# A change to a kernel

A Trainium2 kernel in raw Bass. Each change is traced through the code before it is run; then its result is given, and at the end why.

## The inputs

From the reference program:

~~~python
kernel_name = 'mk_vit_tower_d1_tok_img2048_r4_2ebb69'
~~~

The reference program's inputs, by name, type and shape:

~~~text
x: float32 [4, 1, 128, 128]
L0_tok_blocks: float32 [512, 64]
L0_attn_w_qkv: float32 [1536, 512]
L0_attn_w_proj: float32 [512, 512]
L0_attn_b_proj: float32 [512]
L0_ffn_up_weight: float32 [2048, 512]
L0_ffn_down_weight: float32 [512, 2048]
L0_ffn_up_scale: float32 [2048]
L0_ffn_down_scale: float32 [512]
L0_ffn_output_scale: float32 [1]
~~~

## The kernel

This version passes the check below. Parts that the changes do not touch are left out, as marked.

~~~python
import concourse.bass as bass
from concourse import mybir
from contextlib import ExitStack
P = 128
B, HW, K8 = 4, 128, 8
L = (HW // K8) ** 2
TOK = B * L
PIX = K8 * K8
C = 512
HD = 32
HID = 2048
CT = C // P
TT = TOK // P
TPB = L // P
ST = HID // P
CH = 4 * P
TPC = CH // P
NH = P // HD
G1 = P + NH
BIAS, ONE = 64, 96
XW = ONE + 2
HALF = 0.5
WARM = 5
LN_EPS = 1e-5
ATT_EPS = 1e-15
def vit_tower(nc, uf_t, uf_tok, blocks, blocks_t, w_qkv, w_proj, b_proj, w_up, w_down, up_scale, down_scale,
              out_scale, out):
    f32, f32r = mybir.dt.float32, mybir.dt.float32r
    ALU = mybir.AluOpType
    ACT = mybir.ActivationFunctionType
    with ExitStack() as ctx:
        def sb(name, shape, dt=f32):
            return ctx.enter_context(nc.sbuf_tensor(name, shape, dt))
        def early(*specs):
            with ExitStack() as short:
                return [short.enter_context(nc.sbuf_tensor(n, s, d)) for n, s, d in specs]
        def sem(name):
            return ctx.enter_context(nc.semaphore(name))
        w_sb, uf_raw = early(("w_sb", [P, CT, 3 * C], f32), ("uf_raw", [P, TOK], f32))
        up_raw = sb("up_raw", [P, CT, HID])
        k_hi, k_lo, bt, ba, bc = early(("k_hi", [P, 4, C], f32r), ("k_lo", [P, 4, C], f32r), ("bt", [P, C], f32),
                                            ("ba", [P, CT, P], f32), ("bc", [P, CT, P], f32))
        k_again, g_hi, g_lo, blk, uft, sq_junk = early(
            ("k_again", [P, 2, 4, C], f32), ("g_hi", [P, 2, C], f32r), ("g_lo", [P, 2, C], f32r),
            ("blk", [P, CT, PIX], f32), ("uft", [P, TT, PIX], f32), ("sq_junk", [P, TT, PIX], f32))
        _, _, kq_full = early(("k_too", [P, 2, 4, C], f32), ("g_too", [P, 4, C], f32), ("kq_full", [P, 2, C], f32))
        dn_raw = sb("dn_raw", [P, ST, C])
        q0_hi, q0_lo = early(("q0_hi", [P, CT, CH], f32r), ("q0_lo", [P, CT, CH], f32r))
        x2t1_hi, x2t1_lo = sb("x2t1_hi", [P, CT, CH], f32r), sb("x2t1_lo", [P, CT, CH], f32r)
        ha, hb = early(("ha", [P, C], f32r), ("hb", [P, C], f32r))
        q1_hi, q1_lo = sb("q1_hi", [P, CT, CH], f32r), sb("q1_lo", [P, CT, CH], f32r)
        x2t0_hi, x2t0_lo = sb("x2t0_hi", [P, CT, CH], f32r), sb("x2t0_lo", [P, CT, CH], f32r)
        u1, u2, ma, mb, xa, xa_hi, xa_lo = early(
            ("u1", [P, TOK], f32r), ("u2", [P, TOK], f32r), ("ma", [P, 2 * C], f32r), ("mb", [P, 2 * C], f32r),
            ("xa", [P, TT, XW], f32), ("xa_hi", [P, TT, XW], f32r), ("xa_lo", [P, TT, XW], f32r))
        x2 = sb("x2", [P, 2, C])
        up_sgn, dn_sgn = sb("up_sgn", [P, 2, CT, P], f32r), sb("dn_sgn", [P, 2, C], f32r)
        hid, hid_hi, hid_lo = sb("hid", [P, 2, CH]), sb("hid_hi", [P, 2, CH], f32r), sb("hid_lo", [P, 2, CH], f32r)
        scaled = sb("scaled", [P, 2, C])
        (wp_raw,) = early(("wp_raw", [P, CT, C], f32))
        att, at_hi = sb("att", [P, 2, C]), sb("at_hi", [P, 2, CT, P], f32r)
        wp_hi, wp_lo = sb("wp_hi", [P, CT, C], f32r), sb("wp_lo", [P, CT, C], f32r)
        at_lo = sb("at_lo", [P, 2, CT, P], f32r)
        h_sb = sb("h_sb", [P, TT, C])
        v_hi, v_lo = sb("v_hi", [P, CT, G1], f32r), sb("v_lo", [P, CT, G1], f32r)
        vk = sb("vk", [P, CT, G1])
        vk_hi, vk_lo = sb("vk_hi", [P, 2, CT, G1], f32r), sb("vk_lo", [P, 2, CT, G1], f32r)
        (bp_b,) = early(("bp_b", [P, C], f32))
        ds_b = sb("ds_b", [P, C])
        eps = sb("eps", [P, 1])
        t_copy = sb("t_copy", [P, 2, C])
        os_b = sb("os_b", [P, 1])
        us = sb("us", [P, ST])
        ident = sb("ident", [P, P])
        mean_w = sb("mean_w", [P, P])
        pick = sb("pick", [P, P])
        mask = sb("mask", [P, G1])
        sqb, sqa = sb("sqb", [P, CT]), sb("sqa", [P, TT])
        shift, sd0 = sb("shift", [P, 2]), sb("sd0", [P, 1])
        st1, mv1 = sb("st1", [P, TT, 6]), sb("mv1", [P, TT, 2])
        ve1, sd1, y1, t1, rs1, rr1, es1 = (sb(n, [P, TT]) for n in ("ve1", "sd1", "y1", "t1", "rs1", "rr1", "es1"))
        st2, mv2 = sb("st2", [P, TT, 6]), sb("mv2", [P, TT, 2])
        sd2, y2, t2, rs2 = (sb(n, [P, TT]) for n in ("sd2", "y2", "t2", "rs2"))
        den, rden = sb("den", [P, 2, CT, NH]), sb("rden", [P, 2, CT, NH])
        ps = ctx.enter_context(nc.psum_tensor("ps", [P, 8, C], f32))
        ld_blk, ld_bt, ld_sq, ld_uf, ld_uft = sem("ld_blk"), sem("ld_bt"), sem("ld_sq"), sem("ld_uf"), sem("ld_uft")
        ld_w = [sem(f"ld_w{i}") for i in range(6)]
        ld_wp, ld_bp, ld_os, ld_ds = sem("ld_wp"), sem("ld_bp"), sem("ld_os"), sem("ld_ds")
        ld_up = [sem(f"ld_up{i}") for i in range(4)]
        ld_dn = [sem(f"ld_dn{i}") for i in range(4)]
        st_out = sem("st_out")
        ba_zero, shift_set, meanw_set, pick_0, pick_1, pick_set, ident_0, ident_set = (
            sem("ba_zero"), sem("shift_set"), sem("meanw_set"), sem("pick_0"), sem("pick_1"), sem("pick_set"), sem("ident_0"),
            sem("ident_set"))
        mask_0, mask_set, v_zero, v_one, mb_zero, hb_zero, xa_zero, u2_zero, u2_set, ds_done = (
            sem("mask_0"), sem("mask_set"), sem("v_zero"), sem("v_one"), sem("mb_zero"), sem("hb_zero"),
            sem("xa_zero"), sem("u2_zero"), sem("u2_set"), sem("ds_done"))
        sqb_done, ba_done, ba_sq, mean_done, bc_done = (
            sem("sqb_done"), sem("ba_done"), sem("ba_sq"), sem("mean_done"), sem("bc_done"))
        bt_done, hp_done, hp_hi, hp_lo, hp_dup = (
            sem("bt_done"), sem("hp_done"), sem("hp_hi"), sem("hp_lo"), sem("hp_dup"))
        u1_hi, u2_hi, u1_lo, sqa_done = sem("u1_hi"), sem("u2_hi"), sem("u1_lo"), sem("sqa_done")
        bt_mid, uft_mid = sem("bt_mid"), sem("uft_mid")
        h_done, h_out, h_stat, h_bias = sem("h_done"), sem("h_out"), sem("h_stat"), sem("h_bias")
        ve1_done, sd1_done, xa_done = sem("ve1_done"), sem("sd1_done"), sem("xa_done")
        m_done, m_hi, m_lo, m_dup, vh_done, vl_done = (
            sem("m_done"), sem("m_hi"), sem("m_lo"), sem("m_dup"), sem("vh_done"), sem("vl_done"))
        kq_done, kq_hi, kq_lo = sem("kq_done"), sem("kq_hi"), sem("kq_lo")
        kq_copy, kq_plo = sem("kq_copy"), sem("kq_plo")
        g_done, gh_done, gl_done = sem("g_done"), sem("gh_done"), sem("gl_done")
        vk_done, vk_full, vkh_done, vkl_done = sem("vk_done"), sem("vk_full"), sem("vkh_done"), sem("vkl_done")
        out_done, att_done = sem("out_done"), sem("att_done")
        t_done, th_done, tl_done = sem("t_done"), sem("th_done"), sem("tl_done")
        tc_done, tp_done, eps_set = sem("tc_done"), sem("tp_done"), sem("eps_set")
        wph_done, wpl_done = sem("wph_done"), sem("wpl_done")
        proj_done, h2_done, mv2_done, sd2_done, rs2_done, x2_done = (
            sem("proj_done"), sem("h2_done"), sem("mv2_done"), sem("sd2_done"), sem("rs2_done"), sem("x2_done"))
        upsgn_done, dnsgn_done, up_done, dn_done = sem("upsgn_done"), sem("dnsgn_done"), sem("up_done"), sem("dn_done")
        relu_done, hidh_done, hidl_done, acc_done, mul_done, fin_done = (
            sem("relu_done"), sem("hidh_done"), sem("hidl_done"), sem("acc_done"), sem("mul_done"), sem("fin_done"))
        fin_v = sem("fin_v")
        v_step = sem("v_step")
        order = [("kq", u) for u in range(4)] + [("M", 1), ("M", 2), ("kq", 4), ("kq", 5), ("G", 0), ("kq", 6), ("kq", 7),
                                                 ("G", 1), ("kq", 8), ("kq", 9), ("VK", 0), ("kq", 10), ("kq", 11), ("VK", 1)]
        order += [("kq", 12), ("out", 0), ("kq", 13), ("G", 2), ("out", 1), ("aT", 0), ("kq", 14),
                  ("kq", 15), ("G", 3), ("aT", 1), ("out", 2), ("VK", 2), ("out", 3), ("aT", 2), ("proj", 0),
                  ("VK", 3), ("ln", 0), ("proj", 1)]
        pe_order = order + [("aT", 3), ("proj", 2), ("xT", 0), ("out", 4), ("xT", 1), ("proj", 3), ("xT", 2),
                            ("early up", 0), ("out", 5), ("early up", 1), ("xT", 3)]
        order += [("ln", 1), ("aT", 3), ("xT", 0), ("proj", 2), ("ln", 2), ("xT", 1), ("proj", 3), ("ln", 3),
                  ("out", 4), ("xT", 2), ("xT", 3), ("out", 5)]
        shared = [key for key in order if key[0] in ("G", "aT", "xT")]
        side = [[], [("aT", 4)]]
        for i in range(TPC, TT):
            side += [[("proj", i)], [("out", i + 1)] * (TPC < i < TT - 1) + [("ln", i)], [], [("aT", i + 1)] * (i + 1 < TT),
                     [("xT", i)]]
        ffn = [("up", 0), ("up", 1)] + [(kind, s + (kind == "up") * 2) for s in range(10) for kind in ("down", "up")]
        for step, more in zip(ffn, side):
            order += [step] + more
            pe_order += [step] + more
        turns = {key: n for n, key in enumerate([key for key in order if key[0] in ("aT", "xT")])}
        by_pool = [("aT", 2), ("aT", 3)] + [("xT", i) for i in (0, 1, 2, 4, 5, 6)]
        by_vector = [key for key in turns if key not in by_pool]
        kq_bank = 3 * [0, 1, 2, 3] + [2, 3, 0, 1]
        def bank_of(kind, i):
            if (kind, i) in shared:
                return 4 + shared.index((kind, i)) % 2
            return 6 if kind == "aT" else 7
        def bank_read(key):
            if key[0] == "G":
                return gl_done, key[1] + 1
            return (tc_done, by_pool.index(key) + 1) if key in by_pool else low_half(key)
        def low_half(key):
            return (tp_done, by_pool.index(key) + 1) if key in by_pool else (tl_done, by_vector.index(key) + 1)
        acc_bank = [[2, 3, 4, 5], [6, 7, 2, 3]]
        g_cols = [slice(g * P, (g + 1) * P) for g in range(CT)]
        x2t = [(x2t0_hi, x2t0_lo), (x2t1_hi, x2t1_lo)]
        three = [(0, 0), (0, 1), (1, 0)]
        qs, vs, gs, vks, wps, ats, xas, ks = (((q0_hi, q0_lo), (q1_hi, q1_lo)), (v_hi, v_lo), (g_hi, g_lo),
                                              (vk_hi, vk_lo), (wp_hi, wp_lo), (at_hi, at_lo), (xa_hi, xa_lo),
                                              (k_hi, k_lo))
        def is_k(u):
            return u < 4 or 8 <= u < 12
        def k_tile(u):
            return u if u < 4 else u - 4
        def out_banks(i):
            return 2 if i == TPC else 2 * (i % 2) if i < TPC else 6
        def vk_banks(i):
            return 6 if i < B - 1 else 0
        def proj_bank(i):
            return 6 + i % 2 if i < TPC else 7
        def two_banks(first):
            return ps[:, first:first + 2, 0:2 * G1].rearrange("p a (g c) -> p a g c", g=2)
        def transposed(kind, i, part):
            if kind == "aT":
                return ats[part][:, i % 2]
            return x2t[i // TPC][part][:, :, (i % TPC) * P:(i % TPC + 1) * P]
        def sums_of(t):
            return scaled[:, t % 2, :] if t < TPC + 2 else att[:, t % 2, :]
        block = ctx.enter_context(nc.Block())
        @block.sync
        def _(sp):
            w_v = w_qkv.rearrange("(t p) c -> p t c", p=P)
            sp.dma_start(blk[:], blocks.rearrange("(t p) j -> p t j", p=P)).then_inc(ld_blk, 16)
            sp.dma_start(bt[PIX:P, :], blocks_t).then_inc(ld_sq, 16)
            sp.dma_start(bt[0:PIX, :], blocks_t).then_inc(ld_bt, 16)
            for i, col in enumerate((C, 0, 2 * C)):
                for half in range(2):
                    rows = slice(2 * half, 2 * half + 2)
                    sp.dma_start(w_sb[:, rows, col:col + C], w_v[:, rows, col:col + C]).then_inc(ld_w[2 * i + half], 16)
                    if i == 0 and half == 0:
                        sp.dma_start(uf_raw[0:PIX, :], uf_t).then_inc(ld_uf, 16)
                        sp.dma_start(uf_raw[PIX:P, :], uf_t).then_inc(ld_uf, 16)
                if i == 0:
                    sp.dma_start(uft[:], uf_tok).then_inc(ld_uft, 16)
            sp.dma_start(bp_b[:], b_proj.to_broadcast([P, C])).then_inc(ld_bp, 16)
            sp.dma_start(wp_raw[:], w_proj.rearrange("(t p) c -> p t c", p=P)).then_inc(ld_wp, 16)
            sp.dma_start(os_b[:], out_scale.to_broadcast([P, 1])).then_inc(ld_os, 16)
            sp.dma_start(us[:], up_scale).then_inc(ld_os, 16)
            sp.wait_ge(m_done, 3)
            sp.wait_ge(u1_lo, 1)
            sp.wait_ge(u2_hi, 1)
            up_v = w_up.rearrange("(t p) c -> p t c", p=P)
            for i in range(4):
                cols = slice(i * HID // 4, (i + 1) * HID // 4)
                sp.dma_start(up_raw[:, :, cols], up_v[:, :, cols]).then_inc(ld_up[i], 16)
            sp.wait_ge(vk_done, B)
            sp.wait_ge(kq_plo, 8)
            dn_v = w_down.rearrange("(t p) c -> p t c", p=P)
            for i, rows in enumerate((slice(0, 2), slice(2, 6), slice(6, 10), slice(10, 16))):
                sp.dma_start(dn_raw[:, rows, :], dn_v[:, rows, :]).then_inc(ld_dn[i], 16)
            sp.wait_ge(h_bias, TT)
            sp.dma_start(ds_b[:], down_scale.to_broadcast([P, C])).then_inc(ld_ds, 16)
            out_v = out.rearrange("(t p) c -> p t c", p=P)
# ... lines 215 to 217 left out
            for t, finished, count in ((4, fin_done, 5), (5, fin_done, 6), (6, fin_v, 1), (7, fin_v, 2)):
                sp.wait_ge(finished, count)
                sp.dma_start(out_v[:, t, :], h_sb[:, t, :]).then_inc(st_out, 16)
            sp.wait_ge(st_out, 16 * TT)
        @block.gpsimd
        def _(pool):
            nc.gpsimd.memset(shift[:, 0:1], -HALF / K8).then_inc(shift_set, 1)
            pool.wait_ge(shift_set, 1)
            nc.gpsimd.memset(shift[:, 1:2], -HALF).then_inc(shift_set, 1)
            pool.wait_ge(shift_set, 2)
            nc.gpsimd.memset(mean_w[:], 1.0 / C).then_inc(meanw_set, 1)
            pool.wait_ge(meanw_set, 1)
            nc.gpsimd.memset(ba[:], 0.0).then_inc(ba_zero, 1)
            pool.wait_ge(ba_zero, 1)
            nc.gpsimd.memset(pick[:], 0.0).then_inc(pick_0, 1)
            pool.wait_ge(pick_0, 1)
            nc.gpsimd.affine_select(out=pick[0:PIX, :], in_=pick[0:PIX, :], compare_op=ALU.not_equal, fill=-2.0 / PIX,
                                    base=0, pattern=[[-1, P]], channel_multiplier=1).then_inc(pick_1, 1)
            pool.wait_ge(pick_1, 1)
            nc.gpsimd.memset(pick[PIX:P, BIAS:BIAS + 1], 1.0 / PIX).then_inc(pick_set, 1)
            pool.wait_ge(pick_set, 1)
            nc.gpsimd.memset(pick[PIX:P, ONE:ONE + 1], 1.0 / PIX).then_inc(pick_set, 1)
            pool.wait_ge(pick_set, 2)
            nc.gpsimd.memset(hb[ONE:P, :].bitcast(f32), 0.0).then_inc(hb_zero, 1)
            pool.wait_ge(hb_zero, 1)
            nc.gpsimd.memset(mb[ONE:P, :].bitcast(f32), 0.0).then_inc(mb_zero, 1)
            pool.wait_ge(mb_zero, 1)
            pool.wait_ge(ld_uft, 16)
            nc.gpsimd.tensor_scalar(uft[:], uft[:], -HALF, 0.0, ALU.add, ALU.add).then_inc(uft_mid, 1)
            pool.wait_ge(uft_mid, 1)
            nc.gpsimd.memset(xa[:], 0.0).then_inc(xa_zero, 1)
            pool.wait_ge(xa_zero, 1)
            nc.gpsimd.memset(v_hi[:].bitcast(f32), 0.0).then_inc(v_zero, 1)
            pool.wait_ge(v_zero, 1)
            nc.gpsimd.memset(v_lo[:].bitcast(f32), 0.0).then_inc(v_zero, 1)
            pool.wait_ge(v_zero, 2)
            nc.gpsimd.memset(v_hi[ONE:ONE + 1, :, P:G1].bitcast(f32), 1.0).then_inc(v_one, 1)
            pool.wait_ge(v_one, 1)
            nc.gpsimd.memset(eps[:], LN_EPS).then_inc(eps_set, 1)
            pool.wait_ge(eps_set, 1)
            nc.gpsimd.memset(ident[:], 0.0).then_inc(ident_0, 1)
            pool.wait_ge(ident_0, 1)
            nc.gpsimd.affine_select(out=ident[:], in_=ident[:], compare_op=ALU.not_equal, fill=1.0, base=0,
                                    pattern=[[-1, P]], channel_multiplier=1).then_inc(ident_set, 1)
            pool.wait_ge(ident_set, 1)
            nc.gpsimd.memset(mask[:], 0.0).then_inc(mask_0, 1)
            pool.wait_ge(mask_0, 1)
            for h in range(NH):
                rows = slice(h * HD, (h + 1) * HD)
                nc.gpsimd.memset(mask[rows, rows], 1.0).then_inc(mask_set, 1)
                pool.wait_ge(mask_set, 2 * h + 1)
                nc.gpsimd.memset(mask[rows, P + h:P + h + 1], 1.0).then_inc(mask_set, 1)
                pool.wait_ge(mask_set, 2 * h + 2)
            pool.wait_ge(ld_wp, 16)
            nc.gpsimd.tensor_scalar(wp_hi[:], wp_raw[:], 1.0, 0.0, ALU.mult, ALU.add).then_inc(wph_done, 1)
            pool.wait_ge(wph_done, 1)
            nc.gpsimd.tensor_tensor(wp_lo[:], wp_raw[:], wp_hi[:].bitcast(f32), ALU.subtract).then_inc(wpl_done, 1)
            pool.wait_ge(ld_bp, 16)
            def add_bias(tiles):
                for t in tiles:
                    pool.wait_ge(h_stat, t + 1)
                    nc.gpsimd.tensor_tensor(h_sb[:, t, :], h_sb[:, t, :], bp_b[:], ALU.add).then_inc(h_bias, 1)
            add_bias(range(TPC))
            for kind, i in order:
                if kind == "kq" and i >= 8:
                    pool.wait_ge(kq_copy, i - 7)
                    if is_k(i):
                        dst, hi = k_lo[:, k_tile(i) % 4, :], k_hi[:, k_tile(i) % 4, :]
                    else:
                        dst, hi = q1_lo[:, i % 4, :], q1_hi[:, i % 4, :]
                    nc.gpsimd.tensor_tensor(dst, kq_full[:, i % 2, :], hi.bitcast(f32), ALU.subtract).then_inc(kq_plo, 1)
                if kind == "VK" and i >= 2:
                    pool.wait_ge(vkh_done, i + 1)
                    pool.wait_ge(out_done, TPB * (i - 1))
                    nc.gpsimd.tensor_tensor(vk_lo[:, i % 2], vk[:], vk_hi[:, i % 2].bitcast(f32),
                                            ALU.subtract).then_inc(vkl_done, 1)
                if (kind, i) in by_pool:
                    n = by_pool.index((kind, i))
                    pool.wait_ge(tc_done, n + 1)
                    nc.gpsimd.tensor_tensor(transposed(kind, i, 1), t_copy[:, n % 2, :].rearrange("p (g c) -> p g c", g=CT),
                                            transposed(kind, i, 0).bitcast(f32), ALU.subtract).then_inc(tp_done, 1)
                if (kind, i) == ("xT", 2):
                    add_bias(range(TPC, TT))
            pool.wait_ge(ld_ds, 16)
            pool.wait_ge(ld_os, 32)
            nc.gpsimd.tensor_scalar(ds_b[:], ds_b[:], os_b[:, 0:1], 0.0, ALU.mult, ALU.add).then_inc(ds_done, 1)
            for t in range(TPC + 2):
                pool.wait_ge(mul_done, t + 1)
                nc.gpsimd.tensor_tensor(h_sb[:, t, :], sums_of(t), h_sb[:, t, :], ALU.add).then_inc(fin_done, 1)
        @block.scalar
        def _(act):
            act.wait_ge(meanw_set, 1)
            nc.scalar.activation(sd0[:], mean_w[:, 0:1], ACT.Sqrt)
            act.wait_ge(ld_blk, 16)
            act.wait_ge(shift_set, 2)
            for t in range(CT):
                nc.scalar.activation(sq_junk[:, t, :], blk[:, t, :], ACT.Square, bias=shift[:, 0:1],
                                     scale=1.0 / K8, accum_out=sqb[:, t:t + 1]).then_inc(sqb_done, 1)
            act.wait_ge(ba_zero, 1)
            nc.scalar.activation(ba[:, :, 0:PIX], blk[:], ACT.Copy, bias=2.0 * HALF / PIX,
                                 scale=-2.0 / PIX).then_inc(ba_done, 1)
            act.wait_ge(ld_sq, 16)
            nc.scalar.activation(bt[PIX:P, :], bt[PIX:P, :], ACT.Square,
                                 bias=shift[PIX:P, 1:2]).then_inc(bt_done, 1)
            def high_halves(a, b, cols, bank, done, count, hi, lo, dup):
                high_half(a, cols, bank, done, count, hi)
                duplicates(a, b, cols, bank, count, lo, dup)
            def high_half(a, cols, bank, done, count, hi):
                act.wait_ge(done, count)
                nc.scalar.activation(a[0:ONE + 1, cols], ps[0:ONE + 1, bank, :], ACT.Copy).then_inc(hi, 1)
            def duplicates(a, b, cols, bank, count, lo, dup):
                act.wait_ge(lo, count)
                nc.scalar.activation(b[BIAS:BIAS + 1, cols], ps[BIAS:BIAS + 1, bank, :], ACT.Copy).then_inc(dup, 1)
                nc.scalar.activation(a[PIX:P, cols], ps[0:PIX, bank, :], ACT.Copy).then_inc(dup, 1)
            high_halves(ha, hb, slice(0, C), 3, hp_done, 1, hp_hi, hp_lo, hp_dup)
            act.wait_ge(ld_uf, 32)
            nc.scalar.activation(u2[0:PIX, :], uf_raw[0:PIX, :], ACT.Copy, bias=-HALF).then_inc(u2_hi, 1)
            high_half(ma, slice(0, C), 4, m_done, 1, m_hi)
            act.wait_ge(sqa_done, 1)
            for t in range(TT):
                act.wait_ge(h_done, t + 1)
                nc.scalar.activation(h_sb[:, t, :], ps[:, t % 3, :], ACT.Identity,
                                     bias=sqa[:, t:t + 1]).then_inc(h_out, 1)
            duplicates(ma, mb, slice(0, C), 4, 1, m_lo, m_dup)
            act.wait_ge(ve1_done, 1)
            nc.scalar.activation(sd1[:], ve1[:], ACT.Sqrt).then_inc(sd1_done, 1)
            high_half(ma, slice(C, 2 * C), 5, m_done, 2, m_hi)
            def sign_up(step, c):
                nc.scalar.activation(up_sgn[:, step % 2], up_raw[:, :, bass.ds(c * P, P)], ACT.Sign).then_inc(upsgn_done, 1)
            def sign_down(step, c):
                nc.scalar.activation(dn_sgn[:, step % 2], dn_raw[:, c, :], ACT.Sign).then_inc(dnsgn_done, 1)
            def relu(step, c, wait):
                act.wait_ge(up_done, wait)
                nc.scalar.activation(hid[:, step % 2, :], ps[:, step % 2, :], ACT.Relu,
                                     scale=us[:, bass.ds(c, 1)]).then_inc(relu_done, 1)
            for kind, i in order:
                if kind == "M" and i == 1:
                    duplicates(ma, mb, slice(C, 2 * C), 5, 2, m_lo, m_dup)
                elif kind == "M":
# ... lines 357 to 409 left out
                elif kind == "proj":
                    act.wait_ge(mv2_done, i + 1)
                    act.wait_ge(eps_set, 1)
                    nc.scalar.activation(sd2[:, i:i + 1], mv2[:, i, 1:2], ACT.Sqrt, bias=eps[:]).then_inc(sd2_done, 1)
                elif kind == "up":
                    relu(i, i, i + 1)
# ... lines 416 to 447 left out
                        relu(s, s, ST + s + 1)
                        sign_up(s, s + 2)
                else:
                    act.wait_ge(dn_done, 2 * ST - 3)
                    sign_down(1, ST - 1)
        @block.vector
        def _(dve):
            steps = [0]
            def chain(ins):
                steps[0] += 1
                ins.then_inc(v_step, 1)
                dve.wait_ge(v_step, steps[0])
            def rsqrt(y, t, ve, sd, rs):
                chain(nc.vector.reciprocal(y, sd))
                chain(nc.vector.tensor_tensor(t, y, y, ALU.mult))
                chain(nc.vector.tensor_tensor(t, t, ve, ALU.mult))
                chain(nc.vector.tensor_scalar(t, t, -0.5, 1.5, ALU.mult, ALU.add))
                return nc.vector.tensor_tensor(rs, y, t, ALU.mult)
            nc.vector.memset(u2[PIX:P, :].bitcast(f32), 0.0).then_inc(u2_zero, 1)
            dve.wait_ge(u2_zero, 1)
            nc.vector.memset(u2[BIAS:BIAS + 1, :].bitcast(f32), 1.0).then_inc(u2_set, 1)
            nc.vector.memset(u2[ONE:ONE + 1, :].bitcast(f32), 1.0).then_inc(u2_set, 1)
            dve.wait_ge(sqb_done, CT)
            dve.wait_ge(ba_zero, 1)
            for col in (BIAS, ONE):
                nc.vector.tensor_copy(ba[:, :, col], sqb[:]).then_inc(ba_sq, 1)
            dve.wait_ge(ld_bt, 16)
            nc.vector.tensor_scalar(bt[0:PIX, :], bt[0:PIX, :], -HALF, None, ALU.add).then_inc(bt_mid, 1)
            dve.wait_ge(mean_done, 1)
            nc.vector.tensor_tensor(bc[:], ba[:], ps[:, 7, 0:P].unsqueeze(1).to_broadcast([P, CT, P]),
                                    ALU.subtract).then_inc(bc_done, 1)
            dve.wait_ge(ld_uf, 32)
            nc.vector.tensor_scalar(u1[:], uf_raw[:], -HALF, None, ALU.add).then_inc(u1_hi, 1)
            dve.wait_ge(hp_hi, 1)
            dve.wait_ge(hb_zero, 1)
            nc.vector.tensor_tensor(hb[0:ONE + 1, :], ps[0:ONE + 1, 3, :], ha[0:ONE + 1, :].bitcast(f32),
                                    ALU.subtract).then_inc(hp_lo, 1)
            dve.wait_ge(u1_hi, 1)
            nc.vector.scalar_tensor_tensor(u1[PIX:P, :], uf_raw[PIX:P, :], -HALF, u1[PIX:P, :].bitcast(f32),
                                           op0=ALU.add, op1=ALU.subtract).then_inc(u1_lo, 1)
            dve.wait_ge(uft_mid, 1)
            chain(nc.vector.scalar_tensor_tensor(sq_junk[:], uft[:], 1.0 / PIX, uft[:], op0=ALU.mult, op1=ALU.mult))
            nc.vector.reduce_sum(sqa[:], sq_junk[:], mybir.AxisListType.X).then_inc(sqa_done, 1)
            def m_low(i):
                dve.wait_ge(m_hi, i + 1)
                dve.wait_ge(mb_zero, 1)
                cols = slice(i * C, (i + 1) * C)
                nc.vector.tensor_tensor(mb[0:ONE + 1, cols], ps[0:ONE + 1, 4 + i, :], ma[0:ONE + 1, cols].bitcast(f32),
                                        ALU.subtract).then_inc(m_lo, 1)
            m_low(0)
            for t in range(TT):
                dve.wait_ge(h_out, t + 1)
                nc.vector.bn_stats(st1[:, t, :], h_sb[:, t, :]).then_inc(h_stat, 1)
            dve.wait_ge(h_stat, TT)
            for t in range(TT):
                last = nc.vector.bn_aggr(mv1[:, t, :], st1[:, t, :])
            chain(last)
            nc.vector.tensor_scalar(ve1[:], mv1[:, :, 1], LN_EPS, None, ALU.add).then_inc(ve1_done, 1)
            def features():
                dve.wait_ge(sd1_done, 1)
                dve.wait_ge(ve1_done, 1)
                chain(rsqrt(y1[:], t1[:], ve1[:], sd1[:], rs1[:]))
                chain(nc.vector.tensor_tensor(rr1[:], rs1[:], rs1[:], ALU.mult))
                dve.wait_ge(xa_zero, 1)
                nc.vector.tensor_tensor(xa[:, :, 0:PIX], uft[:], rr1[:].unsqueeze(2).to_broadcast([P, TT, PIX]),
                                        ALU.mult)
                nc.vector.tensor_copy(xa[:, :, BIAS], rr1[:])
                chain(nc.vector.tensor_copy(xa[:, :, ONE], rs1[:]))
# ... lines 516 to 519 left out
            def hidden(slot, relu_wait, hi_wait):
                dve.wait_ge(relu_done, relu_wait)
                nc.vector.tensor_copy(hid_hi[:, slot, :], hid[:, slot, :]).then_inc(hidh_done, 1)
                dve.wait_ge(hidh_done, hi_wait)
                nc.vector.tensor_tensor(hid_lo[:, slot, :], hid[:, slot, :], hid_hi[:, slot, :].bitcast(f32),
                                        ALU.subtract).then_inc(hidl_done, 1)
            def scale_sums(chunk, i):
                t = chunk * TPC + i
                dve.wait_ge(acc_done, t + 1)
                if t == 0:
                    dve.wait_ge(ds_done, 1)
                if 2 <= t < TPC + 2:
                    dve.wait_ge(fin_done, t - 1)
                nc.vector.tensor_tensor(sums_of(t), ps[:, acc_bank[chunk][i], :], ds_b[:],
                                        ALU.mult).then_inc(mul_done, 1)
            features()
            for kind, i in order:
# ... lines 537 to 554 left out
                elif kind == "VK":
# ... lines 556 to 560 left out
                    nc.vector.tensor_tensor(vk[:].rearrange("p (a g) c -> p a g c", a=2), two_banks(vk_banks(i)),
                                            mask[:].unsqueeze(1).unsqueeze(1).to_broadcast([P, 2, 2, G1]),
                                            ALU.mult).then_inc(vk_full, 1)
                    if i < 2:
                        dve.wait_ge(vkh_done, i + 1)
                        nc.vector.tensor_tensor(vk_lo[:, i % 2], vk[:], vk_hi[:, i % 2].bitcast(f32),
                                                ALU.subtract).then_inc(vkl_done, 1)
                elif kind == "out":
# ... lines 569 to 571 left out
                    else:
                        dve.wait_ge(att_done, 2 * i)
                    o = two_banks(out_banks(i))
                    chain(nc.vector.tensor_scalar(den[:, i % 2].rearrange("p (a g) h -> p a g h", a=2), o[:, :, :, P:G1],
                                                  es1[:, i:i + 1], None, ALU.add))
                    chain(nc.vector.reciprocal(rden[:, i % 2], den[:, i % 2]))
                    if i >= 2:
                        dve.wait_ge(t_done, turns[("aT", i - 2)] + 1)
                    for a in range(2):
                        nc.vector.tensor_tensor(
                            att[:, i % 2, a * 2 * P:(a + 1) * 2 * P].rearrange("p (g h d) -> p g h d", g=2, h=NH),
                            o[:, a, :, 0:P].rearrange("p g (h d) -> p g h d", h=NH),
                            rden[:, i % 2, 2 * a:2 * a + 2, :].unsqueeze(3).to_broadcast([P, 2, NH, HD]),
                            ALU.mult).then_inc(att_done, 1)
                elif (kind, i) in by_vector:
                    n = turns[(kind, i)]
# ... lines 588 to 591 left out
                elif kind == "proj":
                    dve.wait_ge(proj_done, i + 1)
                    dve.wait_ge(h_bias, i + 1)
                    nc.vector.tensor_tensor(h_sb[:, i, :], ps[:, proj_bank(i), :], h_sb[:, i, :],
                                            ALU.add).then_inc(h2_done, 1)
                    dve.wait_ge(h2_done, i + 1)
                    chain(nc.vector.bn_stats(st2[:, i, :], h_sb[:, i, :]))
                    nc.vector.bn_aggr(mv2[:, i, :], st2[:, i, :]).then_inc(mv2_done, 1)
                elif kind == "ln":
# ... lines 601 to 606 left out
                    chain(nc.vector.scalar_tensor_tensor(t, t, -0.5, y, op0=ALU.mult, op1=ALU.mult))
                    nc.vector.scalar_tensor_tensor(rs2[:, one], t, 1.5, y, op0=ALU.add, op1=ALU.mult).then_inc(rs2_done, 1)
                    dve.wait_ge(rs2_done, i + 1)
                    if i == 0:
                        dve.wait_ge(kq_done, 16)
                    if i >= 2:
                        dve.wait_ge(t_done, turns[("xT", i - 2)] + 1)
                    nc.vector.tensor_scalar(x2[:, i % 2, :], h_sb[:, i, :], mv2[:, i, 0:1], rs2[:, i:i + 1],
                                            ALU.subtract, ALU.mult).then_inc(x2_done, 1)
                elif kind == "up":
                    if i >= 2:
                        dve.wait_ge(dn_done, i - 1)
                    hidden(i % 2, i + 1, i + 1)
            for chunk, downs, pairs in ((0, 0, 5), (1, ST - 1, 1)):
# ... lines 621 to 636 left out
                else:
                    for i in range(TPC):
                        scale_sums(1, i)
                    for i in (2, 3):
                        t = TPC + i
                        dve.wait_ge(mul_done, t + 1)
                        nc.vector.tensor_tensor(h_sb[:, t, :], sums_of(t), h_sb[:, t, :],
                                                ALU.add).then_inc(fin_v, 1)
        @block.tensor
        def _(pe):
# ... lines 647 to 650 left out
            pe.wait_ge(ba_done, 1)
            pe.wait_ge(ba_sq, 2)
            for t in range(CT):
                last = mm(ps[:, 7, 0:P], mean_w[:], ba[:, t, :], start=(t == 0), stop=(t == CT - 1))
# ... lines 655 to 659 left out
            def centred(i):
                col = (C, 0, 2 * C)[i]
                for t in range(CT):
                    if t % 2 == 0:
                        pe.wait_ge(ld_w[2 * i + t // 2], 16)
                    last = mm(ps[:, 4 + i, :], bc[:, t, :], w_sb[:, t, col:col + C], start=(t == 0), stop=(t == CT - 1))
                last.then_inc(m_done, 1)
# ... lines 667 to 670 left out
            pe.wait_ge(u2_hi, 1)
            pe.wait_ge(u2_set, 2)
            for t in range(TT):
                if t >= 3:
                    pe.wait_ge(h_out, t - 2)
                cols = slice(t * P, (t + 1) * P)
                mm(ps[:, t % 3, :], u1[:, cols], ha[:], start=True, stop=False)
                mm(ps[:, t % 3, :], u2[:, cols], hb[:], start=False, stop=True).then_inc(h_done, 1)
            centred(1)
            def up(step, chunk, wait, tokens=slice(0, CH), more=False):
                pe.wait_ge(upsgn_done, wait)
                for t in range(CT):
                    for part in range(2):
                        last = mm(ps[:, step % 2, tokens], up_sgn[:, step % 2, t, :], x2t[chunk][part][:, t, tokens],
                                  start=(part == 0 and t == 0), stop=(part == 1 and t == CT - 1))
                if not more:
                    last.then_inc(up_done, 1)
            def down(step, chunk, wait, begin=False, end=False):
                pe.wait_ge(dnsgn_done, wait)
                pe.wait_ge(hidl_done, wait)
# ... lines 691 to 702 left out
            for kind, i in pe_order:
# ... lines 704 to 706 left out
                elif kind == "kq":
                    if i < 4:
                        pe.wait_ge(h_out, TT)
                    elif i < 12:
                        pe.wait_ge(kq_lo, i - 3)
                    elif i < 14:
                        pe.wait_ge(kq_copy, i - 9)
                    else:
                        pe.wait_ge(att_done, 2)
                    if i in (0, 4):
                        pe.wait_ge(m_dup, 2 if i == 0 else 4)
                    if is_k(i):
                        t = k_tile(i)
                        cols = slice(t * P, (t + 1) * P)
                        mm(ps[:, kq_bank[i], :], u1[:, cols], ma[:, 0:C], start=True, stop=False)
                        mm(ps[:, kq_bank[i], :], u2[:, cols], mb[:, 0:C], start=False, stop=True).then_inc(kq_done, 1)
                    else:
                        chans = slice(C + (i % 4) * P, C + (i % 4 + 1) * P)
                        chunk = i // 8
                        cols = slice(chunk * CH, (chunk + 1) * CH)
                        mm(ps[:, kq_bank[i], :], ma[:, chans], u1[:, cols], start=True, stop=False)
                        mm(ps[:, kq_bank[i], :], mb[:, chans], u2[:, cols], start=False, stop=True).then_inc(kq_done, 1)
                elif kind == "G":
                    n = shared.index((kind, i))
# ... lines 731 to 742 left out
                elif kind == "VK":
# ... lines 744 to 749 left out
                    if i == B - 1:
                        pe.wait_ge(att_done, 2 * (TPC - 1))
                    pe.wait_ge(gl_done, i + 1)
                    o = two_banks(vk_banks(i))
# ... lines 754 to 758 left out
                elif kind == "out":
# ... lines 760 to 767 left out
                    elif i <= TPC:
                        pe.wait_ge(att_done, 4 if i == 3 else 2 * TPC)
                    else:
                        pe.wait_ge(h2_done, TPC if i == TPC + 1 else i)
                        if i > TPC + 1:
                            pe.wait_ge(*low_half(("aT", i - 1)))
                    o = two_banks(out_banks(i))
                    for g in range(CT):
# ... lines 776 to 778 left out
                    last.then_inc(out_done, 1)
                elif kind in ("aT", "xT"):
                    if (kind, i) in shared:
                        pe.wait_ge(*bank_read(shared[shared.index((kind, i)) - 2]))
                    elif kind == "aT":
                        pe.wait_ge(att_done, 2 * (TPC + 2))
                        pe.wait_ge(h2_done, i)
                    elif i < TT - 1:
                        pe.wait_ge(att_done, 2 * (i + 2))
                    if kind == "aT":
                        pe.wait_ge(att_done, 2 * (i + 1))
                        pe.wait_ge(ident_set, 1)
                        src = att[:, i % 2, :]
                    else:
                        pe.wait_ge(x2_done, i + 1)
                        src = x2[:, i % 2, :]
                    for g in range(CT):
                        last = nc.tensor.transpose(ps[:, bank_of(kind, i), g_cols[g]], src[:, g_cols[g]], ident[:])
                    last.then_inc(t_done, 1)
                elif kind == "proj":
                    if i < 2:
                        pe.wait_ge(vk_full, B - 1)
                        pe.wait_ge(wpl_done, 1)
                    elif i <= TPC:
                        pe.wait_ge(h2_done, i if i == TPC else i - 1)
                    else:
                        pe.wait_ge(*bank_read(("xT", i - 1)))
                    pe.wait_ge(*low_half(("aT", i)))
                    for g in range(CT):
                        for j, (a, b) in enumerate(three):
                            last = mm(ps[:, proj_bank(i), :], ats[a][:, i % 2, g, :], wps[b][:, g, :],
                                      start=(g == 0 and j == 0), stop=(g == CT - 1 and j == 2))
                    last.then_inc(proj_done, 1)
                elif kind == "up":
                    if i < 2:
                        pe.wait_ge(*low_half(("xT", TPC - 2)))
                        pe.wait_ge(*low_half(("xT", TPC - 1)))
                        up(i, 0, i + 1, slice(CH // 2, CH))
                    else:
                        pe.wait_ge(relu_done, i - 1)
                        up(i, 0, i + 1)
                elif kind == "early up":
                    pe.wait_ge(vk_full, B)
                    pe.wait_ge(*low_half(("xT", 1)))
                    up(i, 0, i + 1, slice(0, CH // 2), more=True)
                elif kind == "down":
                    if i == 0:
                        pe.wait_ge(att_done, 2 * (TPC + 1))
                    down(i, 0, i + 1, begin=(i == 0))
            for chunk, pairs in ((0, 5), (1, 1)):
                first = chunk * ST
                with pe.Fori(pairs, ST // 2 - 1) as pair:
                    for d in range(2):
                        s = 2 * pair + d
                        down(d, chunk, s + (first + 1))
                        pe.wait_ge(relu_done, s + (first + 1))
                        up(d, chunk, s + (first + 3))
                if chunk == 0:
                    pe.wait_ge(*low_half(("xT", TT - 2)))
                    pe.wait_ge(*low_half(("xT", TT - 1)))
                    for n in range(4):
                        step = ST - 2 + n
                        down(step, step // ST, step + 1, begin=(step == ST), end=(step == ST - 1))
                        pe.wait_ge(relu_done, ST + n - 1)
                        up(n, 1, ST + n + 1)
# ... lines 844 to 846 left out
def kernel(x, L0_tok_blocks, L0_attn_w_qkv, L0_attn_w_proj, L0_attn_b_proj, L0_ffn_up_weight, L0_ffn_down_weight,
# ... lines 848 to 872 left out
    ins = [nc.dram_tensor(k, v.shape, mybir.dt.float32, kind="ExternalInput").ap() for k, v in arrays.items()]
    out = nc.dram_tensor("out", (TOK, C), mybir.dt.float32, kind="ExternalOutput").ap()
# ... lines 875 to 878 left out
~~~

## The check

Each version is built for the chip and then run in the instruction-level simulator with its race detector on. The run must end, and the outputs must be finite and agree with the reference within bounds. A version can fail by a data race, a semaphore race, a deadlock, NaN or inf, wrong values, a read of memory that it has not written, or a refusal by the build. The simulator fills memory that was never written with NaN and refuses most reads of bytes that still belong to an earlier tile.

## Change 1, to the kernel above

~~~diff
--- before.py
+++ after.py
@@ -75,7 +75,7 @@
         mean_w = sb("mean_w", [P, P])
         pick = sb("pick", [P, P])
         mask = sb("mask", [P, G1])
-        sqb, sqa = sb("sqb", [P, CT]), sb("sqa", [P, TT])
+        sqa = sb("sqa", [P, TT])
         shift, sd0 = sb("shift", [P, 2]), sb("sd0", [P, 1])
         st1, mv1 = sb("st1", [P, TT, 6]), sb("mv1", [P, TT, 2])
         ve1, sd1, y1, t1, rs1, rr1, es1 = (sb(n, [P, TT]) for n in ("ve1", "sd1", "y1", "t1", "rs1", "rr1", "es1"))
@@ -126,11 +126,11 @@
                   ("kq", 15), ("G", 3), ("aT", 1), ("out", 2), ("VK", 2), ("out", 3), ("aT", 2), ("proj", 0),
                   ("VK", 3), ("ln", 0), ("proj", 1)]
         pe_order = order + [("aT", 3), ("proj", 2), ("xT", 0), ("out", 4), ("xT", 1), ("proj", 3), ("xT", 2),
-                            ("early up", 0), ("out", 5), ("early up", 1), ("xT", 3)]
+                            ("early up", 0), ("out", 5), ("early up", 1), ("xT", 3), ("aT", 4)]
         order += [("ln", 1), ("aT", 3), ("xT", 0), ("proj", 2), ("ln", 2), ("xT", 1), ("proj", 3), ("ln", 3),
-                  ("out", 4), ("xT", 2), ("xT", 3), ("out", 5)]
+                  ("out", 4), ("xT", 2), ("xT", 3), ("aT", 4), ("out", 5)]
         shared = [key for key in order if key[0] in ("G", "aT", "xT")]
-        side = [[], [("aT", 4)]]
+        side = [[]]
         for i in range(TPC, TT):
             side += [[("proj", i)], [("out", i + 1)] * (TPC < i < TT - 1) + [("ln", i)], [], [("aT", i + 1)] * (i + 1 < TT),
                      [("xT", i)]]
@@ -188,7 +188,7 @@
                 for half in range(2):
                     rows = slice(2 * half, 2 * half + 2)
                     sp.dma_start(w_sb[:, rows, col:col + C], w_v[:, rows, col:col + C]).then_inc(ld_w[2 * i + half], 16)
-                    if i == 0 and half == 0:
+                    if i == 0 and half == 1:
                         sp.dma_start(uf_raw[0:PIX, :], uf_t).then_inc(ld_uf, 16)
                         sp.dma_start(uf_raw[PIX:P, :], uf_t).then_inc(ld_uf, 16)
                 if i == 0:
@@ -243,7 +243,7 @@
             nc.gpsimd.memset(mb[ONE:P, :].bitcast(f32), 0.0).then_inc(mb_zero, 1)
             pool.wait_ge(mb_zero, 1)
             pool.wait_ge(ld_uft, 16)
-            nc.gpsimd.tensor_scalar(uft[:], uft[:], -HALF, 0.0, ALU.add, ALU.add).then_inc(uft_mid, 1)
+            nc.gpsimd.tensor_scalar(uft[:], uft[:], 1.0, -HALF, ALU.mult, ALU.add).then_inc(uft_mid, 1)
             pool.wait_ge(uft_mid, 1)
             nc.gpsimd.memset(xa[:], 0.0).then_inc(xa_zero, 1)
             pool.wait_ge(xa_zero, 1)
@@ -310,9 +310,8 @@
             nc.scalar.activation(sd0[:], mean_w[:, 0:1], ACT.Sqrt)
             act.wait_ge(ld_blk, 16)
             act.wait_ge(shift_set, 2)
-            for t in range(CT):
-                nc.scalar.activation(sq_junk[:, t, :], blk[:, t, :], ACT.Square, bias=shift[:, 0:1],
-                                     scale=1.0 / K8, accum_out=sqb[:, t:t + 1]).then_inc(sqb_done, 1)
+            nc.scalar.activation(sq_junk[:, 0:CT, :], blk[:], ACT.Square, bias=shift[:, 0:1],
+                                 scale=1.0 / K8).then_inc(sqb_done, 1)
             act.wait_ge(ba_zero, 1)
             nc.scalar.activation(ba[:, :, 0:PIX], blk[:], ACT.Copy, bias=2.0 * HALF / PIX,
                                  scale=-2.0 / PIX).then_inc(ba_done, 1)
@@ -466,11 +465,11 @@
             nc.vector.memset(u2[PIX:P, :].bitcast(f32), 0.0).then_inc(u2_zero, 1)
             dve.wait_ge(u2_zero, 1)
             nc.vector.memset(u2[BIAS:BIAS + 1, :].bitcast(f32), 1.0).then_inc(u2_set, 1)
-            nc.vector.memset(u2[ONE:ONE + 1, :].bitcast(f32), 1.0).then_inc(u2_set, 1)
-            dve.wait_ge(sqb_done, CT)
+            dve.wait_ge(sqb_done, 1)
             dve.wait_ge(ba_zero, 1)
             for col in (BIAS, ONE):
-                nc.vector.tensor_copy(ba[:, :, col], sqb[:]).then_inc(ba_sq, 1)
+                nc.vector.reduce_sum(ba[:, :, col], sq_junk[:, 0:CT, :], mybir.AxisListType.X).then_inc(ba_sq, 1)
+            nc.vector.memset(u2[ONE:ONE + 1, :].bitcast(f32), 1.0).then_inc(u2_set, 1)
             dve.wait_ge(ld_bt, 16)
             nc.vector.tensor_scalar(bt[0:PIX, :], bt[0:PIX, :], -HALF, None, ALU.add).then_inc(bt_mid, 1)
             dve.wait_ge(mean_done, 1)
~~~

### Trace

1. The hunks in order.
- `sqb` is dropped; `sqa` stays.
- `pe_order` and `order` gain `("aT", 4)` (before `("out", 5)` in `order`, after `("xT", 3)` on PE). `side` starts as `[[]]` instead of `[[], [("aT", 4)]]`. This touches `shared`, `bank_of`, `turns`, PSUM banks 4, 6 and 7, `t_done`, `att_done`, and the pairing by `zip(ffn, side)`.
- The `uf_raw` loads are issued after the second half of the first weight load (`ld_uf`).
- The `uft` operation on gpsimd becomes multiply by 1.0, then add -HALF.
- Four Square activations with accumulators become one over `sq_junk[:, 0:CT, :]`; `sqb_done` now reaches 1.
- The vector engine fills `ba` columns 64 and 96 with `reduce_sum` and waits for `sqb_done` 1; the memset of `u2` at partition ONE moves below.

2. Removed name. Do any readers of `sqb` remain? The printed users were the activation and `tensor_copy`, both replaced. The `early` buffers have unchanged sizes, and the only size change is a small one downward.

3. Square and sums. `blk` is [128, 4, 64] and `sq_junk[:, 0:4, :]` has the same shape. The activation increments `sqb_done` once and `dve.wait_ge(sqb_done, 1)` takes exactly that. Each `reduce_sum` over 64 values gives [128, 4], the shape of `ba[:, :, col]`. The sum equals the former accumulator. Both land in SBUF with fp32.

4. Does a later write of `sq_junk` meet the reductions? The vector engine waits `mean_done` 1 before its `scalar_tensor_tensor` into `sq_junk`. The mean matmuls wait `ba_sq` 2, so both reductions are complete. The scalar copy writes `ba` columns 0 to 63 only, disjoint from 64 and 96, and both sides wait for `ba_zero`.

5. `u2` memset. It follows `u2_zero` 1, and it touches partition 96 alone while the other takes 64. PE still waits `u2_set` 2. Nothing printed reads row 96 sooner.

6. Loads. Every printed reader of `uf_raw` waits `ld_uf` 32, the total of both DMAs, so no partial count is used. The Trainium skill's DMA page says a full increment means landed data; 32 is both in full. The order of issue is immaterial.

7. `uft`: 1.0 * x - 0.5 equals x - 0.5 + 0.0. The operators are those already legal for this engine on `wp_hi` in form, and the wait on `ld_uft` 16 stays.

8. The moved transpose: bank. `shared` is G0, G1, G2, aT0, G3, aT1, aT2, aT3, xT0, xT1, xT2, xT3, aT4, indices 0 to 12. So aT4 takes bank 4 + 12 % 2 = 4, formerly bank 6. PE takes the `shared` branch and waits `bank_read(("xT", 2))` = `tc_done` 5, the evacuation of the last user of bank 4. It also waits `att_done` 10.

9. Count of `t_done`. In `order` the transposes run aT0, aT1, aT2, aT3, xT0, xT1, xT2, xT3, aT4; in `pe_order` the same. `turns[("aT", 4)]` is 8 and PE's ninth increment is aT4, so the counts match.

10. Does `down(0, 0, ...)` overwrite bank 4 before aT4 is read? Part of `down` is left out, but `pe.wait_ge(hidl_done, wait)` with 1 is printed. On the vector engine aT4's low half comes before `hidden` of up 0 in `order`, and that queue is FIFO. The low half needs the high half in its operand. This place is closed.

11. What went with the old branch? aT4 used to run
`pe.wait_ge(att_done, 2 * (TPC + 2))`, i.e. 12, and `h2_done` 4. Value 12 means that the vector engine finished reading out 5. `out_banks(5)` is 6, so `two_banks(6)` spans banks 6 and 7. Which later PE instruction relied on this?

12. PE's sequence is now: out 5 (writes banks 6, 7), early up 1, xT3, aT4, up 0, up 1, then proj 4, because `side[1]` is `[("proj", 4)]`. `proj_bank(4)` is 7. The proj branch for i = 4 waits `h2_done` 4 and `low_half(("aT", 4))`.

13. Does either of those cover out 5's read? The vector engine's `order` has proj 3 (the fourth `h2_done`), ln 3, out 4, xT2, xT3, aT4, out 5. Both semaphores are reached before the vector engine begins out 5. It reads `o[:, :, :, P:G1]` and then `o[:, a, :, 0:P]`, with a = 1 in bank 7, afterwards.

14. Could a wait between them cover it? up 0 and up 1 wait `low_half` of xT2 and xT3 and `upsgn_done` 1 and 2, already met by the early ups. `down` 0, with `hidl_done` 1, comes after proj 4. `relu_done` is first waited at up 2. aT4 itself waits only `att_done` 10. No wait for 12 precedes proj 4, so its matmuls write all 512 columns of bank 7 unordered with the vector read of out 5. The Trainium skill's PSUM page makes a TensorE write and a VectorE access to one bank and quadrant a collision, with wrong data for the reader.

15. Is the rest of the schedule whole? `ffn` has 2 + 20 = 22 steps. `side` has 1 + 4 * 5 = 21 entries, formerly 22. `zip` stops after 21 pairs, so `("up", 11)` vanishes from both lists.

16. The consequence: PE enters `pe.Fori(5, 7)` with 11 ups done. At s = 10, `down` waits 11 and up 12 follows as the twelfth increment of `up_done`. At s = 11, `down` waits `hidl_done` 12, which needs a twelfth relu. The scalar loop lines are left out; numbered by step as elsewhere, its relu of step 12 would wait `up_done` 13 while PE is held. That points to a hang, unless the race stops the run sooner.

17. Weighing. The startup hunks close. Two faults remain: the lost `att_done` 12 order before proj 4, and the truncated schedule. proj 4 runs right after up 1, many steps before the loop at step 10, and its missing order rests on printed waits and holds on every schedule. The forecast is a data race on PSUM bank 7 between proj 4's matmuls and the vector read of out 5, with the hang as the later alternative.

Verdict before the run: it fails with a data race (chance of passing: 2 in 100).

### Result

The version failed with a data race.

~~~text
PsumBankConflict: PSUM bank conflict (core 0): PE WRITE(ps) and the earlier DVE READ(ps) both use PSUM bank 7, partitions 0-31, and nothing orders them: the earlier instruction is DVE instruction #119 and engine PE is only synchronized with DVE instructions through #118.
Prior Instruction I-875 : DVE TensorScalarPtr wait:S[att_done]>=10 out=[dt.float32@den_set+16:[[32, 128], [1, 16]]] in=[dt.float32@ps_set+3200:[[4096, 128], [512, 2], [132, 2], [1, 4]], dt.float32@es1_set+5:[[8, 128], [1, 1]]] op0=AluOpType.add reverse0=False op1=AluOpType.bypass reverse1=False apply_transpose=False is_tensor_scalar_addr=False is_scalar_tensor_tensor=False is_tensor_tensor_scan=False negate_second_output=False  update:S[v_step]++1
Current Instruction I-1588 :  PE Matmult wait:S[tl_done]>=4 out=[dt.float32@ps_set+3584:[[4096, 128], [1, 512]]] in=[dt.float32r@wp_hi_set:[[2048, 128], [1, 512]], dt.float32r@at_hi_set:[[1024, 128], [1, 128]]] start_tensor_calc=True stop_tensor_calc=False tile_size=(128, 128) tile_position=(0, 0) 
~~~

## Trying a fix

Step 14 found this: PE `I-1588` is proj 4, waiting `tl_done` 4 and writing bank 7; DVE instruction #119, `I-875`, is out 5's `den` read. PE knows DVE only through #118. Step 15's missing `side` entry also put proj 4 before down 0; an empty entry restores both.

~~~diff
--- before.py
+++ after.py
@@ -131,5 +131,5 @@
                   ("out", 4), ("xT", 2), ("xT", 3), ("aT", 4), ("out", 5)]
         shared = [key for key in order if key[0] in ("G", "aT", "xT")]
-        side = [[]]
+        side = [[], []]
         for i in range(TPC, TT):
             side += [[("proj", i)], [("out", i + 1)] * (TPC < i < TT - 1) + [("ln", i)], [], [("aT", i + 1)] * (i + 1 < TT),
~~~

Down 0 again precedes proj 4 and waits `hidl_done` 1, which the vector engine raises after every read of out 5, so bank 7 is ordered. `side` has 22 entries again, so `("up", 11)` survives and the loops keep their counts. `("aT", 4)` stays in its earlier place, in bank 4. The remaining risk is a left-out scalar or vector line tied to that transpose's old position, or a value fault not yet reached. Chance of passing: 88 in 100.

The patched version passed the check.

The pass confirms that down 0's wait for `hidl_done` 1, placed again before proj 4, orders bank 7; the patched version was not run on a chip. It cures the fault. It gives up proj 4's place ahead of down 0, but keeps aT4's earlier transpose. No explicit wait for out 5 stands in the proj branch, so the order hangs on that position. The startup hunks were not tested alone.

## Why change 1 failed

By the Trainium skill's PSUM page, different engines touching one bank and quadrant must be ordered. Three things had protected proj 4: aT4's old branch, with `att_done` 12, its own wait for `low_half(("aT", 4))`, raised after out 5 while aT4 followed out 5 on the vector queue, and down 0 ahead of it, whose `hidl_done` 1 follows out 5 on the vector queue. The change removed all three. On a chip, an overlap raises a collision and spoils the read, and proj 4 could replace out 5's sums before they are read.

The trace in hindsight. The forecast was right, by the real cause. Steps 11 to 14 decided it, though for the race steps 11 and 17 name only the lost wait for 12: the patched version does without it, because down 0 stands before proj 4 again. The "only" of step 14 passes over the `tc_done` 5 of step 8, which does not order out 5 either.

Recounted: `shared` index 12, `tc_done` 5, `turns` 8, and 22 `ffn` steps against 21 `side` entries. Step 10 leans on queue order. In the failing version PE also meets `tl_done` 4 in proj 4, before down 0; in the patched version the queue order behind `hidl_done` 1 is what closes bank 4.

The hang in step 16 rests on left-out scalar lines and was not run, since the race stopped the run first. The shortened `zip` is printed and real; the patched version has 22 entries again and keeps `("up", 11)`.

To carry over. When an instruction moves to another wait branch, here through its PSUM bank, or to another place in its queue, check which later instructions on the same queue relied on its old wait or on their own old place behind another wait, and recompute their bank's last reader. If the move also shortens a list that is zipped, recount both lengths and see where each later entry now lands.
